# A change to a kernel

A Trainium2 kernel in raw Bass. Each change is traced through the code before it is run; then its result is given, and at the end why.

## The inputs

From the reference program:

~~~python
kernel_name = 'mk_gnn_preln_d4_gnn_r16_8eb32e'
~~~

The reference program's inputs, by name, type and shape:

~~~text
x: float32 [3125, 256]
src: int32 [103125]
dst: int32 [103125]
edge_type_64: int32 [103125]
edge_type_8: int32 [103125]
node_type_4: int32 [3125]
L0_gnn_k_linears: float32 [4, 256, 256]
L0_gnn_q_linears: float32 [4, 256, 256]
L0_gnn_v_linears: float32 [4, 256, 256]
L0_gnn_a_linears: float32 [4, 256, 256]
L0_gnn_relation_att: float32 [8, 4, 64, 64]
L0_gnn_relation_msg: float32 [8, 4, 64, 64]
L0_gnn_relation_pri: float32 [8, 4]
L0_gnn_skip: float32 [4]
L1_gnn_weight: float32 [256, 256]
L1_gnn_attn_l: float32 [4, 64]
L1_gnn_attn_r: float32 [4, 64]
L2_gnn_W_gc: float32 [256, 256]
L2_gnn_b_gc: float32 [256]
L2_gnn_W_res: float32 [256, 256]
L2_gnn_b_res: float32 [256]
L2_gnn_Wg: float32 [256, 64]
L2_gnn_bg: float32 [64]
L2_gnn_w1: float32 [64, 256, 512]
L2_gnn_b1: float32 [64, 512]
L2_gnn_w2: float32 [64, 512, 256]
L2_gnn_b2: float32 [64, 256]
L2_gnn_gamma: float32 [256]
L2_gnn_beta: float32 [256]
L3_gnn_query_emb: float32 [256]
L3_gnn_Wq: float32 [256, 256]
L3_gnn_bq: float32 [256]
L3_gnn_Wk: float32 [256, 256]
L3_gnn_bk: float32 [256]
L3_gnn_Wv: float32 [256, 256]
L3_gnn_bv: float32 [256]
L3_gnn_rel_w: float32 [64, 64]
L3_gnn_Wo: float32 [256, 256]
L3_gnn_bo: float32 [256]
L3_gnn_gamma: float32 [256]
L3_gnn_beta: float32 [256]
~~~

## The kernel

This version passes the check below. Parts that the changes do not touch are left out, as marked.

~~~python
import concourse.bass as bass
from concourse import mybir
from contextlib import ExitStack, contextmanager
F32, BF16, I32, U32 = mybir.dt.float32, mybir.dt.bfloat16, mybir.dt.int32, mybir.dt.uint32
ALU, ACT, AX = mybir.AluOpType, mybir.ActivationFunctionType, mybir.AxisListType
P = 128
N, E, D = 3125, 103125, 256
H, DK = 4, 64
NT, R8, R64 = 4, 8, 64
NB = -(-N // P)
NBP = NB + 1
NP = NBP * P
G = 4
SL = 6
EW = P * G
EP = E + EW
NI = -(-(E // EW + NB + 1) // 12) * 12
BI = 4
NBT = NI // BI
# ... lines 20 to 25 left out
HV = DK + 1
EX, HID, CAP = 64, 512, 1024
# ... lines 28 to 34 left out
    def sb(self, name, shape, dt=F32):
        return self.ctx.enter_context(self.nc.sbuf_tensor(f"{self.name}_{name}", shape, dt))
    def ps(self, name, shape, dt=F32):
        return self.ctx.enter_context(self.nc.psum_tensor(f"{self.name}_{name}", shape, dt))
    def sem(self, name):
        s = self.nc.alloc_semaphore(f"{self.name}_{name}")
        self.sems.append(s)
        return s
# ... lines 43 to 80 left out
def root(nc, act, mv, eps, var_ready, root_ready, n):
    act.wait_ge(var_ready, n)
    act.activation(mv[:, 2:3], mv[:, 1:2], ACT.Sqrt, bias=eps[:, 0:1]).then_inc(root_ready, 1)
# ... lines 84 to 91 left out
def layer0_nodes(nc, A, T, K):
    with Stage(nc, "l0n") as S:
# ... lines 94 to 109 left out
        ones = S.sb("ones", [P, 1])
# ... lines 111 to 122 left out
        both = S.sb("both", [1, 3, NI], I32)
# ... lines 124 to 137 left out
        ra = S.sb("ra", [DK, 2, R8, 2, DK])
        rk = S.sb("rk", [P, 2, R8, DK])
        rv = S.sb("rv", [P, 2, R8, DK])
# ... lines 141 to 157 left out
        pB = [S.ps(f"pB{j}", [P, R8, DK]) for j in range(2)]
# ... lines 159 to 183 left out
        def _(sp):
# ... lines 185 to 195 left out
            for hh in range(2):
                for j in range(2):
                    sp.dma_start(ra[:, j, :, hh, :], A["L0_gnn_relation_att"][:, 2 * j + hh, :, :].rearrange("r d e -> d r e")).then_inc(ra_in, 16)
                    sp.dma_start(rv[hh * DK:(hh + 1) * DK, j, :, :],
# ... lines 200 to 241 left out
        def _(pool):
# ... lines 243 to 251 left out
            pool.memset(ones[:, :], 1.0)
            pool.memset(lower[:, :], 1.0)
            pool.memset(K["ones"][:, :], 1.0)
            pool.memset(K["upper"][:, :], 1.0)
            pool.iota(stepi[:, :].bitcast(I32), pattern=[[EW, NJ]], base=0, channel_multiplier=0)
            pool.iota(itn[:, :].bitcast(I32), pattern=[[1, NI]], base=0, channel_multiplier=0)
            pool.iota(bcol[:, 0:1].bitcast(I32), pattern=[[0, 1]], base=0, channel_multiplier=P)
            pool.iota(K["iota"][:, :].bitcast(I32), pattern=[[1, P]], base=0, channel_multiplier=0)
# ... lines 260 to 262 left out
            pool.affine_select(out=K["upper"][:, :], in_=K["upper"][:, :], compare_op=ALU.is_gt, fill=0.0, base=0, pattern=[[1, P]], channel_multiplier=-1)
# ... lines 264 to 275 left out
        def _(dve):
# ... lines 277 to 297 left out
            def relations():
                dve.wait_ge(ra_in, 16 * 9)
                for hh in range(2):
                    half = slice(hh * DK, (hh + 1) * DK)
                    dve.tensor_scalar(pri[half, :, :], prib[half, :, :].rearrange("p r (j k) -> p k j r", k=2)[:, hh, :, :], DK ** -0.5, None, ALU.mult)
                dve.drain()
                for j in range(2):
                    dve.wait_ge(rk_ps, j + 1)
                    last = dve.tensor_tensor(rk[:, j, :, :], pB[j][:, :, :], pri[:, j, :].unsqueeze(2).to_broadcast([P, R8, DK]), ALU.mult)
                    last.then_inc(rk_done, 1)
            def block_counts():
# ... lines 309 to 318 left out
                dve.tensor_copy(K["iota"][:, :], K["iota"][:, :].bitcast(I32))
                dve.tensor_copy(sel[:, 0, :], itn[:, :].bitcast(I32))
                dve.tensor_copy(K["identb"][:, :], K["ident"][:, :])
                dve.drain()
                dve.tensor_copy(K["iotab"][:, :], K["iota"][:, :])
# ... lines 324 to 384 left out
            def onehots(k):
                at_least(dve, oh_used, k)
                c0 = snap(dve, k * (HS * HG))
                for c in range(HS):
                    for out, w, v in ((ohl, P, lof), (ohh, NBP, hif)):
                        last = dve.tensor_tensor(out[c].rearrange("p (g k) -> p g k", g=HG), K["iota"][0:EC, 0:w].unsqueeze(1).to_broadcast([EC, HG, w]),
# ... lines 391 to 442 left out
        def _(pe):
            pe.wait_ge(consts, 1)
            def turn_relations():
                pe.wait_ge(ra_in, 16 * 9)
                for j in range(2):
                    for r in range(R8):
                        last = pe.transpose(pB[j][:, r, :], ra[:, j, r, :, :].rearrange("p a e -> p (a e)"), K["ident"][0:DK, 0:DK])
# ... lines 450 to 457 left out
            def step(i, more):
# ... lines 459 to 476 left out
                for u in range(2):
                    for c in range(8):
                        k, j, hh = c // 4, c // 2 % 2, c % 2
                        at_least(pe, big_out, snap(pe, i * 16 + (u * 8 + c - 1)))
                        pe.matmul(pB[c % 2][:, :, :].rearrange("p r d -> p (r d)"), kv[hh * DK:(hh + 1) * DK, 2 * k + j, u, :],
                                  (rk, rv)[k][hh * DK:(hh + 1) * DK, j, :, :].rearrange("p r d -> p (r d)"), start=True, stop=True).then_inc(big_ps, 1)
            def block_offsets():
                pe.wait_ge(cnt_built, 1)
                pe.matmul(pOff[:, 0:1], cnt[:, 0:NBP], ones[0:EC, :], start=True, stop=True)
                pe.matmul(pOff[:, 1:2], cnt[:, 1:NBP + 1], ones[0:EC, :], start=True, stop=True).then_inc(off_ps, 1)
# ... lines 487 to 489 left out
            def item_sums():
                pe.wait_ge(val_built, 1)
                for j in range(2):
                    last = pe.matmul(pVal[j], ones[0:NBP, :], val[:, j, :], start=True, stop=True)
# ... lines 494 to 518 left out
        def _(act):
# ... lines 520 to 522 left out
            def turned(i):
                at_least(act, hT_ready, i)
                for u in range(2):
                    act.wait_ge(t_ps[u], snap(act, i + 1))
                    act.activation(hR[:, :, u, :], pT[u][:, 0:2, :], ACT.Relu).then_inc(turned_in, 1)
            def step(i, more):
# ... lines 529 to 534 left out
                act.activation(qs[:, :, :].rearrange("p u n -> p (u n)"), pQ[:, :], ACT.Copy)
                act.activation(kv[:, :, :, :], pKV[:, :, :, :], ACT.Copy).then_inc(kv_ready, 1)
                if more:
                    turned(n)
                for u in range(2):
                    at_least(act, tab_out[u], snap(act, i * 32))
                    for c in range(8):
                        k, hd = c // 4, c % 4
                        act.wait_ge(big_ps, snap(act, i * 16 + (u * 8 + c + 1)))
                        act.activation(tab[:, u, :, k, hd * DK:(hd + 1) * DK], pB[c % 2][:, :, :], ACT.Copy).then_inc(big_out, 1)
# ... lines 545 to 558 left out
            act.wait_ge(deg_clip, 1)
            act.activation(dego[:, :], dego[:, :], ACT.Sqrt).then_inc(deg_root, 1)
def attention_items(nc, name, table, ridx, q, agg, T, K, rel=None):
    with Stage(nc, name) as S:
        SK = 10
        VS = 3
        first = rel is None
        QL = 2 * QS if first else QS
# ... lines 567 to 573 stand in the diff
        prod = S.sb("prod", [P, 2, G, D])
# ... lines 575 to 583 stand in the diff
        df = S.sb("df", [P, 2, H, BI])
# ... lines 585 to 593 stand in the diff
        pC = S.ps("pC", [P, 512])
        pD = S.ps("pD", [P, 512])
        pS = pC[0:BI * G * H, 0:P]
        pM = pC[:, 128:256].rearrange("p (i g k h) -> p i g k h", i=BI, g=G, k=2)
# ... lines 598 to 603 stand in the diff
        s_ps, run_done, fl_ready, fl_ps, flT_ready, m_ps = (S.sem(k) for k in ("s_ps", "run_done", "fl_ready", "fl_ps", "flT_ready", "m_ps"))
# ... lines 605 to 611 stand in the diff
            etb = S.sb("etb", [P, NI * G], BF16)
            pidi = S.sb("pidi", [P, 1], I32)
            pT = [pD[:, :].bitcast(BF16).rearrange("p (c k) -> p c k", c=8), pA[0][:, :].bitcast(BF16).rearrange("p (c k) -> p c k", c=8)]
            dlf_done, rows_bf, rows_ps, rows_T, rows_out, pen_in, pen_d, pen_set = (
                S.sem(k) for k in ("dlf_done", "rows_bf", "rows_ps", "rows_T", "rows_out", "pen_in", "pen_d", "pen_set"))
        else:
            relw = S.sb("relw", [R64, 3, DK], BF16)
            erow = S.sb("erow", [R64, BI * G * P], BF16)
# ... lines 620 to 623 left out
        def live(m):
            return 0 <= m < NBT
        @block.sync
        def _(sp):
            if first:
# ... lines 629 to 637 left out
            def load_rows(m):
                if m >= 2:
                    sp.wait_ge(ohT_ready, m - 1)
                sp.dma_start(drow[:, m % 2, :], T["drow"].rearrange("(o m k) p -> o m (k p)", o=1, m=NBT)[:, m, :].to_broadcast([P, BI * G * P])).then_inc(drow_in[m % 2], 16)
                if not first:
                    if m >= 1:
                        sp.wait_ge(ohrT_ready, m)
                    sp.dma_start(erow[:, :], T["erow"].rearrange("(o m k) p -> o m (k p)", o=1, m=NBT)[:, m, :].to_broadcast([R64, BI * G * P])).then_inc(erow_in, 16)
            def load_queries(n):
                b0 = sp.value_load(K["items"][0:1, 1, n:n + 1], min_val=0, max_val=NB * P)
                if n >= QL:
                    sp.wait_ge(qe_ps, n - QL + 1)
                    if first:
# ... lines 651 to 659 left out
            if first:
# ... lines 661 to 663 left out
            for n in range(1, NI + 12):
                if n < NI:
                    if n % BI == 0 and n // BI + 1 < NBT:
# ... lines 667 to 673 left out
        def _(pool):
            pool.memset(crow[:, :, 0, :], 0.0)
            pool.memset(crow[:, :, 1, :], BIG)
            pool.memset(oneb[:, :], 1.0)
            pool.memset(ch[:, :, 0:1], -BIG)
            pool.memset(acc[:, BI - 1, :, :], 0.0)
            if first:
                pool.memset(K["pen"][:, :, 0:1], -BIG)
                pool.memset(K["pn"][:, :, :, 0:1], -BIG)
                pool.iota(pidi[:, :], pattern=[[0, 1]], base=0, channel_multiplier=1)
# ... lines 684 to 692 left out
        def _(dve):
            dve.wait_ge(consts, 1)
            if first:
                recf = K["recs"][:, :, :, :].bitcast(F32)
                dve.tensor_tensor(dlf, recf[:, :, :, 2], K["itf"][:, :, 0:1].to_broadcast([P, NI, G]), ALU.subtract).then_inc(dlf_done, 1)
                dve.tensor_copy(etb[:, :], recf[:, :, :, 3].rearrange("p i g -> p (i g)"))
                dve.wait_ge(dlf_done, 1)
                dve.tensor_scalar(K["dlb"][:, :, :], dlf, -1.0, float(P), ALU.max, ALU.min).then_inc(rows_bf, 1)
# ... lines 701 to 706 left out
            def onehots(m):
                if m >= 2:
                    dve.wait_ge(ohf_ready, BI * (m - 1))
                    dve.wait_ge(m_ps, m - 1)
                dve.tensor_tensor(oh[:, m % 2, :, :], K["iotab"][:, :].unsqueeze(1).to_broadcast([P, BI * G, P]),
                                  K["dlb"][:, BI * m:BI * m + BI, :].rearrange("p i g -> p (i g)").unsqueeze(2).to_broadcast([P, BI * G, P]),
                                  ALU.is_equal).then_inc(oh_ready, 1)
            def turned_onehots(m):
                dve.wait_ge(drow_in[m % 2], 16 * (m // 2 + 1))
# ... lines 716 to 721 stand in the diff
                    dve.tensor_scalar(ohrT[:, m % 2, :, :].rearrange("p k e -> p (k e)"), erow[:, :], K["pidx"][0:R64, 0:1], None, ALU.is_equal).then_inc(ohrT_ready, 1)
            def keys(n):
                dve.wait_ge(kv_ready[n % SK], 16 * G * (n // SK + 1))
                dve.wait_ge(qe_ps, n + 1)
                if not first:
                    key = kv[:, n % SK, :, 0:D].rearrange("p g (h d) -> p g h d", h=H)
                    dve.tensor_tensor(key, key, pR.unsqueeze(2).to_broadcast([P, G, H, DK]), ALU.add).then_inc(key_done, 1)
            def products(n):
                if not first:
                    dve.wait_ge(key_done, n + 1)
# ... lines 732 to 736 left out
            def run_max(m):
                dve.wait_ge(s_ps, m + 1)
                if first and m == 0:
                    dve.wait_ge(pen_set, 1)
                dve.tensor_tensor_scan(run[:, :], K["pen"][:, m, 0:P], pS, 0.0, ALU.add, ALU.max).then_inc(run_done, 1)
            def run_ends(m):
# ... lines 743 to 745 left out
                dve.scalar_tensor_tensor(out=fl[:, :], in0=K["pen"][:, m, 1:P + 1], scalar=0.0, in1=run[:, :], op0=ALU.is_lt, op1=ALU.mult).then_inc(fl_ready, 1)
            def candidates(m):
                dve.wait_ge(m_ps, m + 1)
                dve.tensor_copy(cand[:, :, :, :], pM[:, :, :, 1, :])
                dve.drain()
                dve.tensor_tensor(cand[:, :, :, :], pM[:, :, :, 0, :], cand[:, :, :, :], ALU.subtract).then_inc(cand_done, 1)
# ... lines 752 to 771 left out
            def weigh(n):
                m, j, v = n // BI, n % BI, n % VS
                dve.wait_ge(w_ready, m + 1)
                if n >= VS:
                    dve.wait_ge(a_ps, n - VS + 1)
                dve.tensor_copy(vw[:, v, :, :, DK], w[:, m % 2, j, :, :])
                dve.tensor_tensor(vw[:, v, AW:G, :, 0:DK], kv[:, n % SK, AW:G, D:2 * D].rearrange("p g (h d) -> p g h d", h=H),
                                  w[:, m % 2, j, AW:G, :].unsqueeze(3).to_broadcast([P, G - AW, H, DK]), ALU.mult).then_inc(vwd_ready, 1)
            def rescale(n):
# ... lines 781 to 784 left out
                dve.tensor_tensor(part[:, :, :], acc[:, (n - 1) % BI, :, :], fac[:, m % 2, :, j].unsqueeze(2).to_broadcast([P, H, HV]), ALU.mult).then_inc(part_done, 1)
            def merge(n):
                dve.wait_ge(part_done, n + 1)
                dve.wait_ge(a_ps, n + 1)
                if n >= BI:
                    dve.wait_ge(stored[n % BI], 16 * (n // BI))
                dve.tensor_tensor(acc[:, n % BI, :, :], part[:, :, :], pA[n % 2][:, 0:H * HV].rearrange("p (h c) -> p h c", h=H), ALU.add).then_inc(item_done, 1)
            turned_onehots(0)
            for t in range(-BI, NI + BI):
                m, j = divmod(t, BI)
                n, r, x = t + BI, t - 3, t - 1
                if first and t == -2:
# ... lines 797 to 816 left out
                if 0 <= r < NI:
                    merge(r)
                if live(m) and j == 0:
                    run_ends(m)
                if live(m) and j == 1:
                    shifted(m)
                    drop_new(m)
                if n < NI:
# ... lines 825 to 831 stand in the diff
        @block.tensor
        def _(pe):
            pe.wait_ge(consts, 1)
            if first:
                pe.wait_ge(rows_bf, 1)
                for c in range(8):
                    k = P if c < 7 else LAST
                    last = pe.transpose(pT[0][0:k, c, :], K["dlb"][:, :, :].rearrange("p i g -> p (i g)")[:, c * P:c * P + k], K["identb"][:, :])
                last.then_inc(rows_ps, 1)
                for c in range(8):
                    k = P if c < 7 else LAST
                    last = pe.transpose(pT[1][0:k, c, :], etb[:, c * P:c * P + k], K["identb"][:, :])
# ... lines 844 to 847 left out
            def queries(n):
                m, j = n // BI, n % BI
                pe.wait_ge(ohT_ready, m + 1)
# ... lines 851 to 853 left out
                for g in range(G):
                    for i in range(3):
                        last = pe.matmul(pQE[n % 2][:, g, :], ohT[:, m % 2, G * j + g, :], qb[:, n % QL, i, :], start=(i == 0), stop=(i == 2))
                if not first:
                    pe.wait_ge(ohrT_ready, m + 1)
                    if n >= 1:
                        pe.wait_ge(key_done, n)
# ... lines 861 to 865 left out
                pe.wait_ge(sc_ready, BI * (m + 1))
                if m >= 1:
                    pe.wait_ge(run_done, m)
                pe.transpose(pS, sc[:, m % 2, :], K["ident"][:, :]).then_inc(s_ps, 1)
            def turn_ends(m):
                pe.wait_ge(fl_ready, m + 1)
                if m >= 1:
                    pe.wait_ge(flT_ready, m)
# ... lines 874 to 886 stand in the diff
                if m >= 1:
                    pe.wait_ge(z_ready, m)
# ... lines 889 to 894 stand in the diff
                pe.wait_ge(vwd_ready, n + 1)
# ... lines 896 to 902 stand in the diff
                m, j = divmod(t, BI)
                n = t + BI
                if live(m) and j == 0:
                    turn_scores(m)
                if live(m) and j == 1:
                    shift(m)
                if n + 1 < NI:
                    queries(n + 1)
                if live(m) and j == 0:
                    turn_ends(m)
# ... lines 913 to 918 stand in the diff
                act.wait_ge(rows_ps, 1)
                act.activation(dT[:, 0, 0:7, :], pT[0][:, 0:7, :], ACT.Copy)
                act.activation(dT[0:LAST, 0, 7, :], pT[0][0:LAST, 7, :], ACT.Copy).then_inc(rows_T, 1)
                act.wait_ge(rows_ps, 2)
                act.activation(dT[:, 1, 0:7, :], pT[1][:, 0:7, :], ACT.Copy)
# ... lines 924 to 933 stand in the diff
                if n >= VS:
                    act.wait_ge(a_ps, n - VS + 1)
                for g in range(g0, g1):
                    for h in range(H):
                        last = act.activation(vw[:, v, g, h, 0:DK], kv[:, n % SK, g, D + h * DK:D + (h + 1) * DK], ACT.Copy, scale=w[:, m % 2, j, g, h:h + 1])
                if g1 == AW:
                    last.then_inc(vwa_ready, 1)
            def turned_ends(m):
# ... lines 942 to 944 left out
                act.activation(flT[:, :, :, :].rearrange("p c k h -> p k c h"), pFL, ACT.Copy).then_inc(flT_ready, 1)
            def weights(m):
                act.wait_ge(df_ready, m + 1)
                if m >= 2:
                    act.wait_ge(part_done, BI * (m - 1))
                act.activation(fac[:, m % 2, :, :], df[:, m % 2, :, :], ACT.Exp).then_inc(fac_ready, 1)
                act.wait_ge(z_ready, m + 1)
# ... lines 952 to 964 stand in the diff
                if y >= 0:
                    weigh(y, 1, AW)
def layer12_nodes(nc, A, T, K, M):
    WX = D + 2 * H
    with Stage(nc, "l12n") as S:
        TB = 4
        AT = (0, 2, 8, 14, 20, NBP)
        GT = (0, 4, 8, 12, 16, 20, 24, NBP)
# ... lines 973 to 991 left out
        pr = S.sb("pr", [P, GW, H, DK])
        tm = S.sb("tm", [P, GW, DK])
# ... lines 994 to 997 left out
        ag = big[:, :, 0:H * HV].rearrange("p b (h c) -> p b h c", h=H)
        gd = big
        pT = S.ps("pT", [P, 4, P])
        pO = [S.ps(f"pO{u}", [P, NT, D]) for u in range(2)]
# ... lines 1002 to 1005 left out
        t_ps, aT_ready, o_ps, x1_ready, var_ready, root_ready, h_ready, h_ps, hT_ready, x_ps, tb_ready = (
            S.sem(k) for k in ("t_ps", "aT_ready", "o_ps", "x1_ready", "var_ready", "root_ready", "h_ready", "h_ps", "hT_ready", "x_ps", "tb_ready"))
# ... lines 1008 to 1015 left out
        def _(sp):
            for j, (a, b) in enumerate(zip(AT, AT[1:])):
                sp.dma_start(big[:, a:b, 0:H * HV], chunk("agg0", a, b)).then_inc(ag_in[j], 16)
# ... lines 1019 to 1044 left out
        def _(dve):
            def scale(j):
                a, b = AT[j], AT[j + 1]
                dve.wait_ge(ag_in[j], 16)
                dve.tensor_scalar(rden[:, a:b, :], ag[:, a:b, :, DK], 1e-30, None, ALU.max)
# ... lines 1050 to 1052 left out
                dve.tensor_tensor(h[:, a:b, :].rearrange("p b (h d) -> p b h d", h=H), ag[:, a:b, :, 0:DK],
                                  rden[:, a:b, :].unsqueeze(3).to_broadcast([P, b - a, H, DK]), ALU.mult).then_inc(scaled, 1)
# ... lines 1055 to 1064 left out
            def typed(t):
                j = next(j for j in range(NA) if t < AT[j + 1])
                dve.wait_ge(x_in[j], 16)
                dve.wait_ge(o_ps, t + 1)
                for k in range(NT):
                    last = dve.scalar_tensor_tensor(out=x[:, t, :], in0=pO[t % 2][:, k, :], scalar=K["mask"][:, t, 1, k:k + 1], in1=x[:, t, :],
# ... lines 1071 to 1083 left out
            scale(0)
            head_weights()
            for t in range(NBP + 2):
                for j in range(1, NA):
                    if t == max(AT[j] - 4, 1):
                        scale(j)
# ... lines 1090 to 1103 left out
            def heads_mean(j):
# ... lines 1105 to 1112 left out
                dve.tensor_tensor(pr[:, 0:b - a, :, :], gd[:, a:b, 0:D].rearrange("p b (h d) -> p b h d", h=H),
                                  al[:, a:b, :].unsqueeze(3).to_broadcast([P, b - a, H, DK]), ALU.mult)
# ... lines 1115 to 1118 left out
                dve.tensor_tensor(xs, xs, tm[:, 0:b - a, :].unsqueeze(2).to_broadcast([P, b - a, H, DK]), ALU.add).then_inc(x2_ready, 1)
# ... lines 1120 to 1141 left out
        def _(pe):
# ... lines 1143 to 1150 left out
            def outputs(t):
# ... lines 1152 to 1154 left out
                for o in range(2):
                    for c in range(2):
                        last = pe.matmul(pO[t % 2][:, 2 * o:2 * o + 2, :].rearrange("p k n -> p (k n)"), aT[:, t % 2, c, :],
                                         wa[:, c, 2 * o:2 * o + 2, :].rearrange("p k n -> p (k n)"), start=(c == 0), stop=(c == 1))
                last.then_inc(o_ps, 1)
# ... lines 1160 to 1187 left out
        def _(act):
# ... lines 1189 to 1191 left out
            with nc.allow_non_contiguous_dma(reason="the ends of the first 3328 edges, once"):
                for t, a in ((si, "src"), (di, "dst")):
                    act.dma_start(t[:, :], A[a][0:NP].rearrange("(b p) -> p b", p=P)).then_inc(edges_in, 16)
            def turned(t):
                act.wait_ge(t_ps, t + 1)
                if t >= 2:
                    act.wait_ge(o_ps, t - 1)
                act.activation(aT[:, t % 2, :, :], pT[:, 0:2, :], ACT.Copy).then_inc(aT_ready, 1)
            def rooted(t):
                act.wait_ge(var_ready, t + 1)
                act.activation(mv[:, t, 2:3], mv[:, t, 1:2], ACT.Sqrt, bias=K["eps"][:, 0:1]).then_inc(root_ready, 1)
            def turned_h(t):
# ... lines 1204 to 1206 left out
                act.activation(hT[:, t % 2, :, :], pH[:, 0:2, :], ACT.Relu).then_inc(hT_ready, 1)
            def projected(t):
# ... lines 1209 to 1211 left out
                act.activation(tb[:, t % TB, :], pX[t % 2][:, 0:WX], ACT.Copy).then_inc(tb_ready, 1)
# ... lines 1213 to 1221 left out
            def positive(j):
# ... lines 1223 to 1225 left out
                for t in range(a, b):
                    act.wait_ge(n_ready, t + 1)
                    last = act.activation(hs[:, j % 2, t - a, :], h[:, t, :], ACT.Relu, scale=K["rdego"][:, t:t + 1])
                    act.activation(h2[:, t, :], h[:, t, :], ACT.Relu)
                last.then_inc(hs_ready, 1)
            for j in range(NG + 1):
# ... lines 1232 to 1237 left out
                if j < NG:
                    act.wait_ge(var2_ready, j + 1)
                    act.activation(mv2[:, a:b, 2], mv2[:, a:b, 1], ACT.Sqrt, bias=K["eps"][:, 0:1]).then_inc(root2_ready, 1)
def sum_items(nc, name, table, A, T, K, M):
    with Stage(nc, name) as S:
# ... lines 1243 to 1247 left out
        oh = S.sb("oh", [P, SL, G, P])
        acc = S.sb("acc", [P, SL, W])
        all_agg = M["agg"]
        pA = [S.ps(f"pA{j}", [P, 512]) for j in range(2)]
        many = lambda k: S.sems_of(k, SL)
        row_ready, oh_ready, a_ps, item_done, filed = (many(k) for k in ("row_ready", "oh_ready", "a_ps", "item_done", "filed"))
# ... lines 1254 to 1258 left out
        def _(pool):
# ... lines 1260 to 1264 left out
            for i in range(NI):
                s, n = turn(i)
                if n:
                    pool.wait_ge(a_ps[s], n)
# ... lines 1269 to 1272 left out
        def _(dve):
# ... lines 1274 to 1277 left out
            def onehots(i):
                s, n = turn(i)
                if n:
                    dve.wait_ge(a_ps[s], n)
                dve.tensor_tensor(oh[:, s, :, :], K["iota"][:, :].unsqueeze(1).to_broadcast([P, G, P]),
                                  dl[:, i, :].unsqueeze(2).to_broadcast([P, G, P]), ALU.is_equal).then_inc(oh_ready[s], 1)
            def add(i):
# ... lines 1285 to 1288 left out
                dve.wait_ge(a_ps[s], n + 1)
                if n:
                    dve.wait_ge(filed[s], n)
                dve.scalar_tensor_tensor(out=acc[:, s, :], in0=acc[:, before, :], scalar=K["itf"][:, i, 1:2], in1=pA[s % 2][:, 0:W],
# ... lines 1293 to 1301 left out
        def _(pe):
            pe.wait_ge(consts, 1)
            for i in range(NI):
                s, n = turn(i)
                pe.wait_ge(oh_ready[s], n + 1)
# ... lines 1307 to 1309 left out
                for g in range(G):
                    last = pe.matmul(pA[s % 2][:, 0:W], oh[:, s, g, :], row[:, s, g, :], start=(g == 0), stop=(g == G - 1))
                last.then_inc(a_ps[s], 1)
        @block.scalar
        def _(act):
            for i in range(NI):
# ... lines 1316 to 1320 left out
                last = act.activation(all_agg[:, bass.ds(b, 1), :].rearrange("p b c -> p (b c)"), acc[:, s, :], ACT.Copy)
                last.then_inc(filed[s], 1)
        @block.sync
        def _(sp):
# ... lines 1325 to 1327 left out
            for j, a in enumerate(("b_gc", "b_res")):
                sp.dma_start(M["bias"][:, j, :], A[f"L2_gnn_{a}"].rearrange("(o n) -> o n", o=1).to_broadcast([P, D])).then_inc(next_in, 16)
# ... lines 1330 to 1334 left out
def route(nc, A, T, K, M):
    with Stage(nc, "gate") as S:
        agg, h2, w, wg, bias, bg, xx = (M[k] for k in ("agg", "h2", "w", "wg", "bias", "bg", "xx"))
# ... lines 1338 to 1349 left out
        oh = S.sb("oh", [P, 2, EX, NBP], BF16)
# ... lines 1351 to 1353 left out
        before = S.sb("before", [P, P], BF16)
        ones = S.sb("ones", [P, P], BF16)
        ps = S.sb("ps", [P, EX, NBP])
        pr = S.sb("pr", [P, 2, EX, NBP])
        at = S.sb("at", [P, NBP, 2])
# ... lines 1359 to 1376 left out
        bank = [S.ps(f"bank{j}", [P, 512]) for j in range(4)]
# ... lines 1378 to 1383 left out
        clipped, rooted, consts, bf_ready, dv_ready, ev_ready, oh_ready, upto_ready = (
            S.sem(k) for k in ("clipped", "rooted", "consts", "bf_ready", "dv_ready", "ev_ready", "oh_ready", "upto_ready"))
# ... lines 1386 to 1389 left out
        def _(pool):
            pool.memset(again[:, :, :], 1.0)
            pool.memset(ones[:, :], 1.0)
            pool.iota(s8i[:, :], pattern=[[P, CAP // P]], base=0, channel_multiplier=0)
            pool.iota(ji[:, :], pattern=[[1, NTILE]], base=0, channel_multiplier=0)
            pool.iota(spare_i[:, :, :], pattern=[[2 * P, NBP], [P, 2]], base=SLOTS, channel_multiplier=1)
# ... lines 1396 to 1405 left out
        def _(dve):
            dve.tensor_scalar(rd[:, :], agg[:, :, D], 1.0, None, ALU.max).then_inc(clipped, 1)
            dve.tensor_tensor(bias[:, 0, :], bias[:, 0, :], bias[:, 1, :], ALU.add)
            dve.tensor_reduce(live[:, :], K["mask"][:, :, 0, :], AX.X, ALU.add)
            dve.tensor_scalar(before[:, :], K["upper"][:, :], 1.0, None, ALU.subtract).then_inc(bf_ready, 1)
# ... lines 1411 to 1417 left out
            def residual(t):
                dve.wait_ge(xx_ps, t + 1)
                dve.tensor_tensor(xx[:, t, :], pXX[t % 2][:, 0:D], bias[:, 0, :], ALU.add).then_inc(xx_ready, 1)
# ... lines 1421 to 1446 left out
            for k in range(2):
                last = dve.tensor_tensor(oh[:, k, :, :], K["iota"][:, 0:EX].unsqueeze(2).to_broadcast([P, EX, NBP]),
                                         ef[:, :, k].unsqueeze(1).to_broadcast([P, EX, NBP]), ALU.is_equal)
            last.then_inc(oh_ready, 1)
            dve.wait_ge(consts, 1)
            dve.wait_ge(oh_ready, 1)
            dve.tensor_tensor(picked[:, :, :], oh[:, 0, :, :], oh[:, 1, :, :], ALU.add)
# ... lines 1454 to 1484 left out
            dve.tensor_tensor(pr[:, :, :, :], oh[:, :, :, :], ps[:, :, :].unsqueeze(1).to_broadcast([P, 2, EX, NBP]), ALU.mult)
            dve.drain()
            for k in range(2):
                dve.tensor_reduce(at[:, :, k], pr[:, k, :, :].rearrange("p e t -> p t e"), AX.X, ALU.add)
            dve.drain()
            dve.tensor_copy(ati[:, 0, :, :], at[:, :, :])
# ... lines 1491 to 1498 left out
            dve.scalar_tensor_tensor(out=at[:, :, :], in0=tile[:, :, :], scalar=float(P), in1=rank[:, :, :], op0=ALU.mult, op1=ALU.add)
            dve.drain()
            dve.tensor_tensor(ok[:, :, :], ok[:, :, :], alive, ALU.mult)
            dve.tensor_tensor(at[:, :, :], at[:, :, :], spare[:, :, :], ALU.subtract)
            dve.drain()
            dve.tensor_tensor(at[:, :, :], at[:, :, :], ok[:, :, :], ALU.mult)
            dve.drain()
            dve.tensor_tensor(at[:, :, :], at[:, :, :], spare[:, :, :], ALU.add)
            dve.drain()
            dve.tensor_copy(to[:, :, :], at[:, :, :]).then_inc(to_ready, 1)
            dve.tensor_scalar(at[:, :, :], at[:, :, :], float(SLOTS + P - 1), None, ALU.min)
# ... lines 1510 to 1519 left out
        def _(act):
            act.wait_ge(clipped, 1)
            act.activation(rd[:, :], rd[:, :], ACT.Sqrt).then_inc(rooted, 1)
            def turned(t):
# ... lines 1524 to 1526 left out
                act.activation(mT[:, t % 2, :, :].rearrange("p c k -> p (c k)"), pT[t % 2][:, :], ACT.Copy).then_inc(mT_ready, 1)
            def turned_xx(t):
# ... lines 1529 to 1531 left out
                act.activation(xT[:, t % 2, :, :].rearrange("p c k -> p (c k)"), pT2[t % 2][:, 0:2 * P], ACT.Copy).then_inc(xT_ready, 1)
# ... lines 1533 to 1540 left out
        def _(pe):
# ... lines 1542 to 1582 left out
            pe.matmul(pCount[0:EX, 0:1], upto[:, :, NBP - 1], ones[:, 0:1], start=True, stop=True).then_inc(count_ps, 1)
# ... lines 1584 to 1593 left out
            pe.matmul(pFirst[0:EX, 0:1], K["upper"][0:EX, 0:EX], nt[:, :], start=True, stop=True).then_inc(first_ps, 1)
            pe.wait_ge(dg_ready, 1)
            pe.matmul(pBase[:, 0:EX], K["ones"][0:EX, :], dg[:, :], start=True, stop=True)
            pe.matmul(pTiles[0:1, 0:NTILE], K["ones"][0:EX, 0:1], jf[:, :], start=True, stop=True).then_inc(base_ps, 1)
# ... lines 1598 to 1716 left out
def combine(nc, A, T, K, M):
    with Stage(nc, "comb") as S:
# ... lines 1719 to 1731 left out
        pM = S.ps("pM", [P, 512])
# ... lines 1733 to 1761 left out
        def _(dve):
            dve.wait_ge(c_in, 32)
            dve.tensor_reduce(va[:, :], K["mask"][:, :, 0, :], AX.X, ALU.add).then_inc(va_ready, 1)
            def first(t):
# ... lines 1766 to 1799 left out
            def scale(j):
# ... lines 1801 to 1819 left out
        def _(act):
            act.wait_ge(va_ready, 1)
            for t in range(NBP):
                act.activation(xx[:, t, :], xx[:, t, :], ACT.Copy, scale=va[:, t:t + 1]).then_inc(xm_ready, 1)
            for j in range(4):
                act.wait_ge(d_ready, j + 1)
                act.activation(quarter(SQ, j), quarter(Y, j), ACT.Square).then_inc(sq_ready, 1)
            act.wait_ge(v_ready, 1)
            act.activation(sd[:, :], sd[:, :], ACT.Sqrt).then_inc(s_ready, 1)
def layer3_nodes(nc, A, T, K, M):
    with Stage(nc, "l3n") as S:
# ... lines 1831 to 1837 left out
        oneb = S.sb("oneb", [3, P], BF16)
# ... lines 1839 to 1882 left out
        def _(pool):
            bias, flat = b[:, :, :].rearrange("p k n -> p (k n)"), bsel[:, :, :].rearrange("p k n -> p (k n)")
# ... lines 1885 to 1974 left out
        def _(act):
            def rooted(j):
                c0, c1 = CT[j], CT[j + 1]
                act.wait_ge(var_ready, j + 1)
                act.activation(mv[:, c0:c1, 2], mv[:, c0:c1, 1], ACT.Sqrt, bias=K["eps"][:, 0:1]).then_inc(root_ready, 1)
            def turned(t):
# ... lines 1981 to 1983 left out
                act.activation(eT[:, t % 2, :, :], pE[t % 2][:, 0:2, :], ACT.Copy).then_inc(eT_ready, 1)
            def positive(t):
                act.wait_ge(hp_ready, t + 1)
                act.activation(h[:, t, :], hp[:, t % R, :], ACT.Relu).then_inc(h_ready, 1)
            def stored(t):
# ... lines 1989 to 1992 left out
                act.activation(q3[:, t % R, 0, :], pQ[t % 2][:, 0:D], ACT.Copy, scale=DK ** -0.5).then_inc(first_ready, 1)
                act.activation(kv[:, t % R, :, :].rearrange("p k n -> p (k n)"), pK[t % 2][:, :], ACT.Copy).then_inc(kv_ready, 1)
# ... lines 1995 to 2005 left out
def output(nc, A, T, K, out):
    with Stage(nc, "fin") as S:
# ... lines 2008 to 2023 left out
        pA = [S.ps(f"pA{u}", [P, 4, P]) for u in range(2)]
        pO = [S.ps(f"pO{u}", [P, 512]) for u in range(4)]
        w_in, gb_in = S.sem("w_in"), S.sem("gb_in")
        ag_in, v_in, h_in, x_in = (S.sems_of(k, NC) for k in ("ag_in", "v_in", "h_in", "x_in"))
        none_ready, v_masked, x_shifted, a_ready, a_ps, aT_ready, o_ps, o_used, var_ready, root_ready, y_ready, stored = (
            S.sem(k) for k in ("none_ready", "v_masked", "x_shifted", "a_ready", "a_ps", "aT_ready", "o_ps", "o_used", "var_ready", "root_ready", "y_ready", "stored"))
# ... lines 2030 to 2048 left out
        def _(pool):
            pool.wait_ge(gb_in, 32)
            for j, (c0, c1) in enumerate(zip(CT, CT[1:])):
                pool.wait_ge(v_in[j], 16)
                pool.wait_ge(none_ready, j + 1)
                pool.tensor_tensor(heads(v[:, c0:c1, :]), heads(v[:, c0:c1, :]), none[:, c0:c1, :].unsqueeze(3).to_broadcast([P, c1 - c0, H, DK]), ALU.mult).then_inc(v_masked, 1)
# ... lines 2055 to 2057 left out
        def _(dve):
            def emptied(j):
                c0, c1 = CT[j], CT[j + 1]
                dve.wait_ge(ag_in[j], 16)
                dve.tensor_scalar(none[:, c0:c1, :], ag[:, c0:c1, :, DK], 0.0, None, ALU.is_equal).then_inc(none_ready, 1)
# ... lines 2063 to 2072 left out
            def residual(j):
                c0, c1 = CT[j], CT[j + 1]
                dve.wait_ge(h_in[j], 16)
                for t in range(c0, c1):
                    dve.wait_ge(o_ps, t + 1)
                    dve.tensor_tensor(h[:, t, :], h[:, t, :], pO[t % 4][:, 0:D], ALU.add).then_inc(o_used, 1)
# ... lines 2079 to 2111 left out
        def _(pe):
            def turned(t):
# ... lines 2114 to 2120 left out
                last.then_inc(a_ps, 1)
            def projected(t):
# ... lines 2123 to 2127 left out
                pe.matmul(pO[t % 4][:, 0:D], K["ones"][0:1, :], bo[:, :], start=False, stop=True).then_inc(o_ps, 1)
# ... lines 2129 to 2137 left out
        def _(act):
# ... lines 2139 to 2142 left out
            def rooted(j):
                c0, c1 = CT[j], CT[j + 1]
                act.wait_ge(var_ready, j + 1)
                act.activation(mv[:, c0:c1, 2], mv[:, c0:c1, 1], ACT.Sqrt, bias=K["eps"][:, 0:1]).then_inc(root_ready, 1)
            for j in range(NC):
                for t in range(CT[j], CT[j + 1]):
                    act.wait_ge(a_ps, t + 1)
                    if t >= 2:
                        act.wait_ge(o_ps, t - 1)
                    act.activation(aT[:, t % 2, :, :], pA[t % 2][:, 0:2, :], ACT.Copy).then_inc(aT_ready, 1)
# ... lines 2153 to 2160 left out
def build(nc, A, out):
    ctx = ExitStack()
    with ctx:
        T = {k: nc.dram_tensor(f"t_{k}", s, d, **({"kind": "ExternalOutput"} if DEBUG else {})).ap() for k, (s, d) in SCRATCH.items()}
        sb = lambda name, shape, dt=F32: ctx.enter_context(nc.sbuf_tensor(f"k_{name}", shape, dt))
        K = {"ident": sb("ident", [P, P]), "ones": sb("ones", [P, P]), "upper": sb("upper", [P, P]), "iota": sb("iota", [P, P]),
             "iotab": sb("iotab", [P, P], BF16), "identb": sb("identb", [P, P], BF16),
             "eps": sb("eps", [P, 1]), "items": sb("items", [1, 6, NI], I32),
             "recs": sb("recs", [P, NI, G, 4], I32), "itf": sb("itf", [P, NI, 4]),
             "dlb": sb("dlb", [P, NI, G], BF16), "penall": sb("pen", [P, NBT, P + 1], BF16), "pn": sb("pn", [P, NBT, H, BI + 1]),
             "mask": sb("mask", [P, NBP, 2, NT]), "rdego": sb("rdego", [P, NBP]),
# ... lines 2172 to 2176 left out
        with ExitStack() as held:
            on = lambda name, shape: held.enter_context(nc.sbuf_tensor(f"moe_{name}", shape, F32))
            M = {"xx": on("xx", [P, NBP, D])}
# ... lines 2180 to 2208 left out
~~~

## The check

Each version is built for the chip and then run in the instruction-level simulator with its race detector on. The run must end, and the outputs must be finite and agree with the reference within bounds. A version can fail by a data race, a semaphore race, a deadlock, NaN or inf, wrong values, a read of memory that it has not written, or a refusal by the build. The simulator fills memory that was never written with NaN and refuses most reads of bytes that still belong to an earlier tile. The race detector takes semaphore waits and drains, with what follows from them, as order. Queue order serves between TensorE's matmuls and transposes, except in the row-tile case below; on another engine it does not order a compute instruction's write after an earlier compute instruction's read, whatever the distance. It also counts as data races, when nothing orders them, two engines on one PSUM bank and 32-partition quadrant, reads included; two matmuls from different row tiles of one tiling mode into one bank and quadrant; and two Pool instructions in which different Q7 cores both read or both write the same 16 partitions, the cores being counted from each operand's start partition. A wait on an engine's compute instruction covers its earlier compute instructions. Most reads of SBUF or PSUM bytes last written under another tensor's name are refused, padding included.

## Change 1, to the kernel above

~~~diff
--- before.py
+++ after.py
@@ -567,7 +567,8 @@
         LEAD = 3
         QPARTS = 1
         kv = S.sb("kv", [P, SK, G, 2 * D])
-        oh = S.sb("oh", [P, 2, BI * G, P], BF16)
+        OS = 2 if first else 6
+        oh = S.sb("oh", [P, 2, BI * G, P], BF16) if first else None
         ohT = S.sb("ohT", [P, 2, BI * G, P], BF16)
         drow = S.sb("drow", [P, 2, BI * G * P], BF16)
         qb = S.sb("qb", [P, QL, 3, D], BF16)
@@ -575,9 +576,10 @@
         sc = S.sb("sc", [P, 2, BI * G * H])
         run = S.sb("run", [BI * G * H, P])
         fl = S.sb("fl", [BI * G * H, P], BF16)
-        flT = S.sb("flT", [P, BI * G, 2, H], BF16)
-        crow = S.sb("crow", [1, BI * G, 2, H], BF16)
-        oneb = S.sb("oneb", [1, P], BF16)
+        FT = BF16 if first else F32
+        flT = S.sb("flT", [P, BI * G, 2, H], FT)
+        crow = S.sb("crow", [1, BI * G, 2, H], FT)
+        oneb = S.sb("oneb", [1, P], FT)
         cand = S.sb("cand", [P, BI, G, H])
         ch = S.sb("ch", [P, H, BI + 1])
         mxb = S.sb("mxb", [P, 2, H, BI + 1], BF16)
@@ -585,9 +587,9 @@
         fac = S.sb("fac", [P, 2, H, BI])
         z = S.sb("z", [P, BI * G * H])
         w = S.sb("w", [P, 2, BI, G, H])
-        ohf = S.sb("ohf", [P, 2, G, P])
+        ohf = S.sb("ohf", [P, OS, G, P])
         vw = S.sb("vw", [P, VS, G, H, HV])
-        part = S.sb("part", [P, H, HV])
+        part = S.sb("part", [P, H, HV]) if first else K["dlf"][:, 0:H * HV // G, :].rearrange("p i g -> p (i g)").rearrange("p (h c) -> p h c", h=H)
         acc = S.sb("acc", [P, BI, H, HV])
         pQE = [S.ps(f"pQE{j}", [P, G, D]) for j in range(2)]
         pA = [S.ps(f"pA{j}", [P, 512]) for j in range(2)]
@@ -598,6 +600,7 @@
         pSh = pC[:, 256:320].rearrange("p (k h) -> p k h", k=BI * G)
         pFL = pC[:, 320:384].bitcast(BF16).rearrange("p (k c h) -> p k c h", k=2, c=BI * G)
         pR = pD[:, 0:G * DK].rearrange("p (g d) -> p g d", g=G)
+        pO = pD[:, G * DK:2 * G * DK].bitcast(BF16).rearrange("p (g e) -> p g e", g=G)
         consts, prelude_done, relw_in = S.sem("consts"), S.sem("prelude_done"), S.sem("relw_in")
         kv_ready, q_in, drow_in, stored = S.sems_of("kv_ready", SK), S.sems_of("q_in", QL), S.sems_of("drow_in", 2), S.sems_of("stored", BI)
         oh_ready, ohT_ready, qe_ps, prod_done, sc_ready = (S.sem(k) for k in ("oh_ready", "ohT_ready", "qe_ps", "prod_done", "sc_ready"))
@@ -605,7 +608,7 @@
         cand_done, ch_done, mx_ready, d1_done, df_ready = (S.sem(k) for k in ("cand_done", "ch_done", "mx_ready", "d1_done", "df_ready"))
         sh_ps, z_ready, fac_ready, w_ready, ohf_ready = (S.sem(k) for k in ("sh_ps", "z_ready", "fac_ready", "w_ready", "ohf_ready"))
         vwa_ready, vwd_ready, a_ps, part_done, item_done = (S.sem(k) for k in ("vwa_ready", "vwd_ready", "a_ps", "part_done", "item_done"))
-        key_done, ohrT_ready = S.sem("key_done"), S.sem("ohrT_ready")
+        key_done, ohrT_ready, o_ps = S.sem("key_done"), S.sem("ohrT_ready"), S.sem("o_ps")
         if first:
             dT = S.sb("dT", [P, 2, 8, P], BF16)
             dlf = K["dlf"][:, :, :]
@@ -716,6 +719,8 @@
                 if m >= 2:
                     dve.wait_ge(qe_ps, BI * (m - 1))
                     dve.wait_ge(sh_ps, m - 1)
+                    if not first:
+                        dve.wait_ge(o_ps, BI * (m - 1))
                 dve.tensor_scalar(ohT[:, m % 2, :, :].rearrange("p k e -> p (k e)"), drow[:, m % 2, :], K["pidx"][:, 0:1], None, ALU.is_equal).then_inc(ohT_ready, 1)
                 if not first:
                     dve.wait_ge(erow_in, 16 * (m + 1))
@@ -825,7 +830,7 @@
                     scores(n)
                 if j == 2 and m + 2 < NBT:
                     turned_onehots(m + 2)
-                if j == 3 and m + 1 < NBT:
+                if first and j == 3 and m + 1 < NBT:
                     onehots(m + 1)
                 if 0 <= x < NI:
                     weigh(x)
@@ -874,13 +879,17 @@
                 pe.transpose(pFL[:, 0, :, :].rearrange("p c h -> p (c h)"), fl[:, :], K["identb"][0:BI * G * H, 0:BI * G * H])
                 pe.transpose(pFL[:, 1, :, :].rearrange("p c h -> p (c h)"), K["pen"][:, m, 1:P + 1], K["identb"][0:BI * G * H, 0:BI * G * H]).then_inc(fl_ps, 1)
             def spread(m):
-                pe.wait_ge(oh_ready, m + 1)
+                if first:
+                    pe.wait_ge(oh_ready, m + 1)
+                else:
+                    pe.wait_ge(ohf_ready, BI * (m + 1))
                 if m >= 1:
                     pe.wait_ge(cand_done, m)
                 pe.wait_ge(flT_ready, m + 1)
                 pe.matmul(pM.rearrange("p i g k h -> p (i g k h)"), oneb[:, :], crow[:, :, :, :].rearrange("p c k h -> p (c k h)"), start=True, stop=False)
                 for c in range(BI * G):
-                    last = pe.matmul(pM[:, c // G, c % G, :, :].rearrange("p k h -> p (k h)"), oh[:, m % 2, c, :], flT[:, c, :, :].rearrange("p k h -> p (k h)"), start=False, stop=(c == BI * G - 1))
+                    spot = oh[:, m % 2, c, :] if first else ohf[:, (BI * m + c // G) % OS, c % G, :]
+                    last = pe.matmul(pM[:, c // G, c % G, :, :].rearrange("p k h -> p (k h)"), spot, flT[:, c, :, :].rearrange("p k h -> p (k h)"), start=False, stop=(c == BI * G - 1))
                 last.then_inc(m_ps, 1)
             def shift(m):
                 pe.wait_ge(mx_ready, m + 1)
@@ -889,6 +898,14 @@
                 for c in range(BI * G):
                     last = pe.matmul(pSh[:, c, :], ohT[:, m % 2, c, :], mxb[:, m % 2, :, 1 + c // G], start=True, stop=True)
                 last.then_inc(sh_ps, 1)
+            def turn_onehots(n):
+                m, j = n // BI, n % BI
+                pe.wait_ge(ohT_ready, m + 1)
+                if n >= 1:
+                    pe.wait_ge(ohf_ready, n)
+                for g in range(G):
+                    last = pe.transpose(pO[:, g, :], ohT[:, m % 2, G * j + g, :], K["identb"][:, :])
+                last.then_inc(o_ps, 1)
             def sums(n):
                 v = n % VS
                 pe.wait_ge(vwa_ready, n + 1)
@@ -896,7 +913,7 @@
                 if n >= 2:
                     pe.wait_ge(item_done, n - 1)
                 for g in range(G):
-                    last = pe.matmul(pA[n % 2][:, 0:H * HV], ohf[:, n % 2, g, :], vw[:, v, g, :, :].rearrange("p h c -> p (h c)"), start=(g == 0), stop=(g == G - 1))
+                    last = pe.matmul(pA[n % 2][:, 0:H * HV], ohf[:, n % OS, g, :], vw[:, v, g, :, :].rearrange("p h c -> p (h c)"), start=(g == 0), stop=(g == G - 1))
                 last.then_inc(a_ps, 1)
             queries(0)
             for t in range(-BI, NI + BI):
@@ -913,6 +930,8 @@
                     spread(m)
                 if 0 <= t - 2 < NI:
                     sums(t - 2)
+                if not first and 0 <= t + 4 < NI:
+                    turn_onehots(t + 4)
         @block.scalar
         def _(act):
             if first:
@@ -924,10 +943,14 @@
                 act.activation(dT[0:LAST, 1, 7, :], pT[1][0:LAST, 7, :], ACT.Copy).then_inc(rows_T, 1)
             def widen(n):
                 m, j = n // BI, n % BI
-                act.wait_ge(oh_ready, m + 1)
-                if n >= 2:
-                    act.wait_ge(a_ps, n - 1)
-                act.activation(ohf[:, n % 2, :, :], oh[:, m % 2, G * j:G * j + G, :], ACT.Copy).then_inc(ohf_ready, 1)
+                if n >= OS:
+                    act.wait_ge(a_ps, n - OS + 1)
+                if first:
+                    act.wait_ge(oh_ready, m + 1)
+                    act.activation(ohf[:, n % OS, :, :], oh[:, m % 2, G * j:G * j + G, :], ACT.Copy).then_inc(ohf_ready, 1)
+                else:
+                    act.wait_ge(o_ps, n + 1)
+                    act.activation(ohf[:, n % OS, :, :], pO, ACT.Copy).then_inc(ohf_ready, 1)
             def weigh(n, g0, g1):
                 m, j, v = n // BI, n % BI, n % VS
                 act.wait_ge(w_ready, m + 1)
@@ -952,13 +975,19 @@
                 if m >= 2:
                     act.wait_ge(vwd_ready, BI * (m - 1))
                 act.activation(w[:, m % 2, :, :, :].rearrange("p i g h -> p (i g h)"), z[:, :], ACT.Exp).then_inc(w_ready, 1)
+            if not first:
+                for n in range(3):
+                    widen(n)
             for t in range(0, NI + 1):
                 m, j = divmod(t, BI)
                 y = t - 1
                 if live(m) and j == 1:
                     weights(m)
+                if not first and t + 3 < NI:
+                    widen(t + 3)
+                if first and y >= 0:
+                    widen(y)
                 if y >= 0:
-                    widen(y)
                     weigh(y, 0, 1)
                 if live(m) and j == 0:
                     turned_ends(m)
~~~

### Trace

1. The diff, hunk by hunk. The later layer (`first` false) is the one altered.
- `OS` is 2 or 6; `oh` is dropped when not `first`.
- `flT`, `crow`, `oneb` become F32 when not `first`.
- `ohf` gets `OS` slots; `part` becomes a view of `K["dlf"]`.
- New `pO`: BF16 view of `pD[:, 256:512]`; `pR` is `pD[:, 0:256]`.
- New semaphore `o_ps`.
- DVE `turned_onehots` gains a wait on `o_ps`.
- DVE loop call `onehots(m + 1)` only when `first`.
- PE `spread` waits on `ohf_ready` and reads `ohf` in place of `oh`.
- New PE `turn_onehots`: four transposes of `ohT` into `pO`, increments `o_ps`.
- `sums` reads slot `n % OS`.
- PE loop calls `turn_onehots(t + 4)` last in each trip.
- ACT `widen` copies `pO` into `ohf`.
- ACT calls `widen(0..2)` first, then `widen(t + 3)`.

2. Sizes. `NB` = 25, `E // EW` = 201, so 227 rounds up to `NI` = 228 and `NBT` = 57. `NI * G` = 912 = 7·128 + 16, consistent with the eight-chunk transposes. `part` takes `H * HV // G` = 260 / 4 = 65 rows of `dlf`, 65 ≤ 228, giving 260 elements. SBUF per partition: `oh` −8192, `ohf` +8192 (4096 to 12288), `part` −1040, `flT` +256, `crow` +256, `oneb` +256. The net is −272 bytes, so space is not at issue. PSUM: no new tensor; `pQE` 2×2 banks, `pA` 2, `pC` 1, `pD` 1 make 8.

3. Operands. `pO` is 256 fp32 = 512 BF16 = [4, 128], starting at byte 1024, with even runs; the transposes write BF16 from BF16 `ohT`, using `identb`. `spread` now has F32 on both sides (`oneb`/`crow`, `ohf`/`flT`). ACT reading BF16 from PSUM into F32 SBUF is legal. `rescale` writes `part` with `dve.tensor_tensor(part...)` before `merge` waits `part_done, n + 1` and reads it, under the name of `dlf` itself.

4. Does the removal of `onehots` leave a read of `None`? The printed call is guarded. Whether lines 797 to 816 call `onehots(0)` without a `first` guard is left out. The diff does not touch such a line, so nothing is concluded from it.

5. Who sits on `pD`? It is `[P, 512]` fp32, 2048 bytes, one bank. The users when not `first`:
- PE `queries(n)` writes `pR` after `pe.wait_ge(key_done, n)` (the matmuls themselves, lines 861 on, are left out).
- DVE `keys(n)` reads `pR` on all 128 partitions after `dve.wait_ge(qe_ps, n + 1)`, then increments `key_done`.
- PE `turn_onehots(n)` writes `pO` on 128 partitions.
- ACT `widen(n)` reads `pO` on 128 partitions.

The Trainium skill's page "PSUM — Partial Sum Buffer" states that two engines on one bank and quadrant collide even at different columns, reads against reads included, and the check counts this as a data race.

6. PE order by hand. `queries(0)`; t = −4: `queries(1)`, `turn_onehots(0)`; t = −3: `queries(2)`, `turn_onehots(1)`; in general trip t issues `queries(t + 5)` and then `turn_onehots(t + 4)`. Last: t = 222 gives `queries(227)`, `turn_onehots(226)`; t = 223 gives `turn_onehots(227)`.

7. Is `turn_onehots(0)` ordered with DVE's read of `pR`? It waits only `ohT_ready` ≥ 1. Before it, `queries(1)` waited `key_done` ≥ 1, so `keys(0)` is finished. `queries(1)` then brings `qe_ps` to 2, which releases `keys(1)` on DVE. `keys(1)` reads bank `pD` while PE goes on to the four transposes into the same bank. PE has no wait on `key_done` ≥ 2 until `queries(2)`, which comes after. Conversely `keys(1)` waits on `kv_ready[1]` and `qe_ps` ≥ 2, both independent of `turn_onehots(0)`. No t ≥ 0 work exists yet on ACT that could chain them, except `widen`, and DVE has no printed wait on `ohf_ready` once `onehots` is gone. The DVE read and the PE write on `pD` are unordered in both directions.

8. Second pair: ACT against PE. `widen(0)` waits `o_ps` ≥ 1 and reads `pO`. PE's next trip starts with `queries(2)`, which writes `pR` after `key_done` ≥ 2. The wait `pe.wait_ge(ohf_ready, n)` with n = 1 stands in `turn_onehots(1)`, after `queries(2)`. So ACT's read of bank `pD` and PE's write of `pR` have no order. `widen(0)` and `keys(1)` likewise have none, a read against a read on one bank. The left-out lines predate the change, when `ohf_ready` for item 0 came only at t = 1, so a wait there on it this early would not fit the passing code.

9. A middle trip, t = 100: `queries(105)` waits `key_done` ≥ 105 and releases `keys(105)`; `turn_onehots(104)` waits `ohT_ready` ≥ 27 and `ohf_ready` ≥ 104. `sums(98)` between them waits `vwd_ready` ≥ 99, given by DVE `weigh(98)` in its trip 99, where n is 103. That is earlier than item 105, so the same gap recurs.

10. The bytes of `pO` themselves. `turn_onehots(n)` waits `ohf_ready` ≥ n, so `widen(n − 1)` has read them; `widen(n)` waits `o_ps` ≥ n + 1. Both directions are closed for those bytes.

11. Could a deadlock come first? `spread(0)` at PE t = 0 needs `ohf_ready` ≥ 4. `turn_onehots(0..3)` were issued at t = −4 to −1; ACT runs `widen(0..2)` and then `widen(3)` at t = 0 before `turned_ends(0)`. `widen(6)` at ACT t = 3 needs `a_ps` ≥ 1 from `sums(0)` at PE t = 2, and `o_ps` ≥ 7 from the end of that trip; `sums(0)` needs ACT `weigh(0)` at t = 1. `spread(1)` at t = 4 needs 8: `widen(7)` at ACT t = 4 needs `sums(1)` and `turn_onehots(7)`, both PE t = 3. `turned_onehots(2)` at DVE t = 2 needs `o_ps` ≥ 4, given at PE t = −1. These trips show no cycle.

12. Slots of `ohf`. `widen(n)` overwrites item n − 6 after `a_ps` ≥ n − 5, that is `sums(n − 6)`, issued at PE trip n − 4. `spread` of that item's batch runs at trip 4·((n − 6)//4) ≤ n − 6, earlier on PE, and the wait covers it. `ohT` reuse: `o_ps` ≥ `BI * (m - 1)` covers the transposes of batch m − 2. Totals: 3 + 225 widens = 228 = `BI * NBT`, matching the last `spread`.

13. Weighing. The counts, slots and shapes hold. The fault is the placing of `pO` in the bank that holds `pR`: steps 7 and 8 give unordered pairs of engines on `pD` from the first trips of the later layer, whatever the schedule. An unguarded `onehots(0)` in unseen lines would stop the build earlier, but the printed lines do not show one. The forecast is a data race by PSUM bank conflict.

Verdict before the run: it fails with a data race (chance of passing: 6 in 100).

### Result

The version failed with a data race.

~~~text
PsumBankConflict: PSUM bank conflict (core 0): DVE READ(l3e_pD) and the earlier PE WRITE(l3e_pD) both use PSUM bank 7, partitions 0-31, and nothing orders them: the earlier instruction is PE instruction #10941 and engine DVE is only synchronized with PE instructions through #10937.
Prior Instruction I-72813 :  PE Matmult out=[dt.bfloat16@l3e_pD_set+896:[[1024, 128], [1, 128]]] in=[dt.bfloat16@k_identb_set:[[128, 128], [1, 128]], dt.bfloat16@l3e_ohT_set+384:[[4096, 128], [1, 128]]] start_tensor_calc=True stop_tensor_calc=True is_transpose=True tile_size=(128, 128) tile_position=(0, 0)  update:S[l3e_o_ps]++1
Current Instruction I-67080 : DVE TensorTensor wait:S[l3e_qe_ps]>=2 out=[dt.float32@l3e_kv_set+2048:[[20480, 128], [512, 4], [1, 256]]] in=[dt.float32@l3e_kv_set+2048:[[20480, 128], [512, 4], [1, 256]], dt.float32@l3e_pD_set:[[512, 128], [64, 4], [0, 4], [1, 64]]] op=AluOpType.add  update:S[l3e_key_done]++1
~~~

## Trying a fix

Step 7 found it: the Matmult updating `l3e_o_ps` at offset 896 is `turn_onehots(0)`'s last transpose, and the DVE add waiting `l3e_qe_ps` >= 2 is `keys(1)`, both in bank 7. A repair that keeps `pO` in the bank of `pR` must serialize `pR` and `pO`, ACT's pairs in step 8 included, without a cycle.

~~~diff
--- before.py
+++ after.py
@@ -864,4 +864,6 @@
                     if n >= 1:
                         pe.wait_ge(key_done, n)
+                    if n >= 2:
+                        pe.wait_ge(ohf_ready, n - 1)
                     for g in range(G):
                         for i in range(3):
@@ -904,4 +906,5 @@
                 if n >= 1:
                     pe.wait_ge(ohf_ready, n)
+                pe.wait_ge(key_done, min(n + 2, NI))
                 for g in range(G):
                     last = pe.transpose(pO[:, g, :], ohT[:, m % 2, G * j + g, :], K["identb"][:, :])
@@ -924,4 +927,6 @@
                 if live(m) and j == 1:
                     shift(m)
+                if not first and 0 <= t + 3 < NI:
+                    turn_onehots(t + 3)
                 if n + 1 < NI:
                     queries(n + 1)
@@ -931,6 +936,4 @@
                 if 0 <= t - 2 < NI:
                     sums(t - 2)
-                if not first and 0 <= t + 4 < NI:
-                    turn_onehots(t + 4)
         @block.scalar
         def _(act):
~~~

The bank's users now form one chain: `keys(n + 1)`, `turn_onehots(n)`, `widen(n)`, `queries(n + 2)`, `keys(n + 2)`. `turn_onehots(t + 3)` precedes `turn_ends`, and ACT runs `widen(t + 3)` before `turned_ends`, so neither waits in a circle; `shift` precedes both at j = 1. `spread` still finds its four items, and `min` caps the last count at 228. Left-out DVE ordering and the `dlf` view, not yet exercised far, are the remaining risks. Chance of passing: 82 in 100.

The patched version passed the check.

The pass confirms that `pR` and `pO` can share `pD` when each use waits for the last one, and that the build and the left-out DVE order do not stop the moved call; the patched version was not run on a chip. This cures the fault and keeps the change. No hunk was tested alone.

## Why change 1 failed

The rule stands in the check and in the Trainium skill's page "PSUM — Partial Sum Buffer": two engines on one bank and 32-partition quadrant need an order, even at different columns.

In the passing kernel `pR` was protected by `dve.wait_ge(qe_ps, n + 1)` and `pe.wait_ge(key_done, n)`, and nothing else printed used the bank in that layer.

A chip would be harmed where the two overlap: the page reports a `PSUM_COLLISION` error and mostly wrong data for a colliding reader.

The trace in hindsight. Step 7 decided it, on the bank identified in step 5, and both hold.

The run of change 1 settles step 4: the build was not stopped by an unguarded `onehots(0)`. Steps 5, 7 and 8 rested partly on the left-out end of `queries`; the message confirms that `qe_ps` ≥ 2 releases the read of `pD`. Steps 9 and 11 took DVE's trip order from partly left-out lines, and that run stopped before those trips.

The pairs of step 8 were not reported, because the run stopped at the first conflict. The patched version orders `widen(0)` before the write of `queries(2)` with the wait on `ohf_ready` in `queries`, and `keys(1)` before `widen(0)` with the wait on `key_done` in `turn_onehots` and the wait on `o_ps` in `widen`; no run tried one of the two added waits without the other. The patched version issues `turn_onehots` one trip later than step 6 lists, and its pass shows no deadlock in the new order.

To carry over. When a change places a new view in the free columns of an existing PSUM tensor, list every engine that touches that bank and check, for each two engines that use the same 32-partition quadrant of it, that their accesses are ordered, directly or through other waits. Waits that protect only the new view's own bytes do not order it against the bank's other users.
